# A change to a kernel

A Trainium2 kernel in raw Bass. Each change is traced through the code before it is run; then its result is given, and at the end why.

## The inputs

From the reference program:

~~~python
kernel_name = 'mk_decoder_preln_d4_seqx_r8_42da43'
~~~

The reference program's inputs, by name, type and shape:

~~~text
x: float32 [128, 64, 128]
ctx_1024: float32 [128, 64, 128]
mask_Bx1xSxS2_bf0: bool [128, 1, 64, 64]
L0_attn_Wq: float32 [128, 128]
L0_attn_Wk: float32 [128, 128]
L0_attn_Wv: float32 [128, 128]
L0_attn_Wo: float32 [128, 128]
L0_attn_bo: float32 [128]
L0_attn_Aq: float32 [16, 128]
L0_attn_Bq: float32 [128, 16]
L0_attn_Ak: float32 [16, 128]
L0_attn_Bk: float32 [128, 16]
L0_attn_Av: float32 [16, 128]
L0_attn_Bv: float32 [128, 16]
L0_attn_Ao: float32 [16, 128]
L0_attn_Bo: float32 [128, 16]
L0_xattn_w_q: float32 [128, 128]
L0_xattn_b_q: float32 [128]
L0_xattn_w_k: float32 [128, 128]
L0_xattn_b_k: float32 [128]
L0_xattn_w_v: float32 [128, 128]
L0_xattn_b_v: float32 [128]
L0_xattn_w_o: float32 [128, 128]
L0_xattn_b_o: float32 [128]
L0_ffn_gate_weight: float32 [64, 128]
L0_ffn_e_bias: float32 [64]
L0_ffn_w1: float32 [64, 64, 128]
L0_ffn_w2: float32 [64, 128, 64]
L0_ffn_w3: float32 [64, 64, 128]
L0_ffn_shared_gate: float32 [128, 128]
L0_ffn_shared_up: float32 [128, 128]
L0_ffn_shared_down: float32 [128, 128]
L1_attn_qkv_w: float32 [384, 128]
L1_attn_qkv_b: float32 [384]
L1_attn_proj_w: float32 [128, 128]
L1_attn_proj_b: float32 [128]
L1_attn_rel_pos_emb: float32 [255, 128]
L1_xattn_Wq: float32 [128, 128]
L1_xattn_bq: float32 [128]
L1_xattn_Wk: float32 [128, 128]
L1_xattn_bk: float32 [128]
L1_xattn_Wv: float32 [128, 128]
L1_xattn_bv: float32 [128]
L1_xattn_gamma: float32 [128]
L1_xattn_beta: float32 [128]
L1_ffn_w_gate: float32 [512, 128]
L1_ffn_w_up: float32 [512, 128]
L1_ffn_w_down: float32 [128, 512]
L2_attn_wq: float32 [128, 128]
L2_attn_wk: float32 [32, 128]
L2_attn_wv: float32 [32, 128]
L2_attn_wo: float32 [128, 128]
L2_xattn_wq: float32 [128, 128]
L2_xattn_wk: float32 [128, 128]
L2_xattn_wv: float32 [128, 128]
L2_xattn_wo: float32 [128, 128]
L2_xattn_bo: float32 [128]
L2_ffn_gate_w: float32 [16, 128]
L2_ffn_up_w: float32 [16, 512, 128]
L2_ffn_up_b: float32 [16, 512]
L2_ffn_gw: float32 [16, 512, 128]
L2_ffn_gb: float32 [16, 512]
L2_ffn_down_w: float32 [16, 128, 512]
L2_ffn_down_b: float32 [16, 128]
L2_ffn_sh_gate_w: float32 [256, 128]
L2_ffn_sh_up_w: float32 [256, 128]
L2_ffn_sh_down_w: float32 [128, 256]
L3_attn_Wq: float32 [128, 128]
L3_attn_bq: float32 [128]
L3_attn_Wk: float32 [8, 128]
L3_attn_Wv: float32 [8, 128]
L3_attn_bv: float32 [8]
L3_attn_Wo: float32 [128, 128]
L3_attn_bo: float32 [128]
L3_xattn_wq_w: float32 [128, 128]
L3_xattn_wq_b: float32 [128]
L3_xattn_wk_w: float32 [128, 128]
L3_xattn_wk_b: float32 [128]
L3_xattn_wv_w: float32 [128, 128]
L3_xattn_wv_b: float32 [128]
L3_xattn_wo_w: float32 [128, 128]
L3_xattn_wo_b: float32 [128]
L3_xattn_ln_g: float32 [128]
L3_xattn_ln_b: float32 [128]
L3_ffn_Wq: float32 [128, 128]
L3_ffn_Wk: float32 [128, 128]
L3_ffn_Wv: float32 [128, 128]
L3_ffn_Wo: float32 [128, 128]
L3_ffn_g1: float32 [128]
L3_ffn_b1: float32 [128]
L3_ffn_g2: float32 [128]
L3_ffn_b2: float32 [128]
L3_ffn_Wg: float32 [128, 8]
L3_ffn_W1: float32 [8, 128, 64]
L3_ffn_W2: float32 [8, 64, 128]
~~~

## The kernel

This version passes the check below. Parts that the changes do not touch are left out, as marked.

~~~python
from contextlib import ExitStack, contextmanager
import numpy as np
import concourse.bass as bass
from concourse import mybir
F32 = mybir.dt.float32
U8 = mybir.dt.uint8
U32 = mybir.dt.uint32
I32 = mybir.dt.int32
BF16 = mybir.dt.bfloat16
ALU = mybir.AluOpType
ACT = mybir.ActivationFunctionType
AX = mybir.AxisListType
P = 128
D = 128
S = 64
B = 128
T = B * S
TILES = T // P
QUADS = TILES // 4
QW = 4 * P
HEADS = 16
HD = D // HEADS
GROUPS = 4
GH = HEADS // GROUPS
# ... lines 25 to 27 left out
ATTENTIONS = ["L0_attn", "L0_xattn", "L1_attn", "L1_xattn", "L2_attn", "L2_xattn", "L3_attn", "L3_xattn", "L3_ffn"]
NA = len(ATTENTIONS)
CROSS = {"L0_xattn", "L1_xattn", "L2_xattn", "L3_xattn"}
SCALES = {a: HD ** -0.5 for a in ATTENTIONS}
SCALES["L1_xattn"] = 1.0
SCALES["L3_xattn"] = 1.0 / (float(np.float32(np.sqrt(np.float16(HD)))) + 1e-8)
OUT_BIAS = {"L0_attn", "L0_xattn", "L1_attn", "L2_xattn", "L3_attn", "L3_xattn"}
POST_NORM = {"L1_xattn": 0, "L3_xattn": 1}
QUERY_BIAS = {"L0_xattn", "L1_attn", "L1_xattn", "L3_attn", "L3_xattn"}
KEY_BIAS = {"L0_xattn", "L1_attn", "L1_xattn", "L3_xattn"}
VALUE_BIAS = {"L0_xattn", "L1_attn", "L1_xattn", "L3_attn", "L3_xattn"}
# ... lines 39 to 138 left out
    k.e_added = new("e_added")
    k.e_sindex = new("e_sindex")
    k.e_sig = new("e_sig")
    k.e_gated = new("e_gated")
    k.e_h3 = new("e_h3")
    k.e_hid = new("e_hid")
    k.e_xT = new("e_xT")
    k.e_h1 = new("e_h1")
    k.e_w_ready = [new(f"e_w{b}") for b in range(4)]
    k.e_x_ready = [new(f"e_x{b}") for b in range(4)]
def large_experts_semaphores(k, new):
    k.r_scoreT = new("r_scoreT")
    k.r_logitT = new("r_logitT")
    k.c_io = new("c_io")
    k.c_zero = new("c_zero")
    k.c_chain = new("c_chain")
    k.c_psum = new("c_psum")
    k.c_chain2 = new("c_chain2")
    k.c_total = new("c_total")
    k.g_biased = new("g_biased")
    k.g_index = new("g_index")
    k.g_xT_psum = new("g_xT_psum")
    k.g_col = new("g_col")
    k.g_scaled = new("g_scaled")
    k.g_added = [new("g_added0"), new("g_added1")]
    k.g_sindex = new("g_sindex")
    k.g_y = new("g_y")
    k.g_silu = new("g_silu")
    k.g_up = new("g_up")
    k.g_hid = new("g_hid")
    k.g_xT = new("g_xT")
    k.g_gate = new("g_gate")
    k.g_w_ready = [new("g_w0"), new("g_w1")]
    k.g_x_ready = [new("g_x0"), new("g_x1")]
class Kernel:
    pass
@contextmanager
def phase(k, *makers):
    handles = []
    k.phases += 1
    def new(name):
        handles.append(k.nc.alloc_semaphore(name=f"{name}_phase{k.phases}"))
        return handles[-1]
    for semaphores in makers:
        semaphores(k, new)
    yield
    k.nc.clear_and_free_semaphores(handles)
    k.nc.all_engine_barrier()
def tile_pipeline(eng, step, depth, count=TILES, unroll=2):
    lead = -(-depth // unroll) * unroll
    rounds = count // unroll
    for it in range(lead):
        step(it, it % unroll, count)
    with eng.Fori(lead // unroll, rounds) as group:
        for u in range(unroll):
            step(unroll * group + u, u, None)
    for it in range(unroll * rounds, count + depth - 1):
        step(it, it % unroll, count)
def ends_free(it, par):
    return it - par + 2
def active(it, back, ends):
    return ends is None or 0 <= it - back < ends
def positive(value):
    return not isinstance(value, int) or value > 0
NB = 3
def attention_semaphores(k, new):
    k.ctx_loaded = new("ctx_loaded")
    k.loads_passed = new("loads_passed")
    k.mv_part = new("mv_part")
    k.mean_done = new("mean_done")
    k.mv_done = new("mv_done")
    k.var_done = new("var_done")
    k.rstd_done = new("rstd_done")
    k.nmr_done = new("nmr_done")
    k.xn_done = new("xn_done")
    k.held_done = new("held_done")
    k.bias_done = new("bias_done")
    k.front_psum = new("front_psum")
    k.mT_done = new("mT_done")
    k.kT_done = new("kT_done")
# ... lines 219 to 225 stand in the diff
    k.s2_psum = new("s2_psum")
# ... lines 227 to 233 stand in the diff
    k.v_done = new("v_done")
    k.o_psum = new("o_psum")
# ... lines 236 to 242 stand in the diff
    k.post_sum = new("post_sum")
    k.post_mv_part = new("post_mv_part")
    k.post_mean_done = new("post_mean_done")
    k.post_mv_done = new("post_mv_done")
    k.post_var_done = new("post_var_done")
    k.post_rstd_done = new("post_rstd_done")
    k.post_nmr_done = new("post_nmr_done")
    k.post_scaled = new("post_scaled")
    k.post_gained = new("post_gained")
    k.post_done = new("post_done")
def depth_of(name):
    return {"L1_xattn": 11, "L3_xattn": 9}.get(name, 7)
def post_back(name):
    return {"L1_xattn": 8, "L3_xattn": 6}[name]
def upto(it, back, ends, count=TILES):
    if ends is None:
        return it - back + 1
    return max(0, min(count, it - back + 1))
def wait(eng, sem, value):
    if positive(value):
        eng.wait_ge(sem, value)
def fronts(name, it, ends):
    last = TILES + (1 if name == "L3_xattn" else 3)
    return it if ends is None else min(last, it)
def values_read(k, name):
    return k.v_raw if name == "L1_xattn" else k.v_done
def scores_read(k, name):
    return k.guard_done if name == "L1_xattn" else k.exp_done
def head_pos(g, h):
    return (g % 2) * 512 + (g // 2) * GH * S + h * S
def attention_loads(k, sp, name):
    if name not in CROSS:
        return
    def passed(sem, value):
        if positive(value):
            sp.wait_ge(sem, value)
# ... lines 279 to 285 stand in the diff
            passed(k.z_stored, 32 * upto(it - 1, 6, ends))
            passed(k.y_read, upto(it, 6, ends))
            for b in range(2):
                sp.dma_start(k.z_dram[bass.ds((it - 6) * P + S * b, S), :]
                              .rearrange("s c -> (s c)").rearrange("(h q d) -> q h d", h=HEADS, d=HD),
                             k.o[S * b:S * b + S, par, :].rearrange("p (h d) -> p h d", d=HD)
                             ).then_inc(k.z_stored, 16)
        if name == "L1_xattn" and active(it, 7, ends):
            passed(k.z_loaded, 16 * upto(it - 1, 7, ends))
            passed(k.z_stored, 32 * upto(it - 1, 6, ends))
            passed(k.post_sum, upto(it - 2, 8, ends))
            sp.dma_start(k.z[:, (par - 7) % NB, :], k.z_dram[bass.ds((it - 7) * P, P), :]).then_inc(k.z_loaded, 16)
    tile_pipeline(sp, step, depth_of(name), unroll=NB)
def attention_pool(k, pool, name):
    nc = k.nc
    a = ATTENTIONS.index(name)
    stream = k.held if name == "L3_ffn" else k.x
    masks = k.key_scale[:, a, :].rearrange("p (h o) -> p h o", o=1).broadcast_to([P, GH, P])
    def step(it, par, ends):
        if active(it, 1, ends):
            xt = stream[:, bass.ds((it - 1) * P, P)]
            buf = (par - 1) % NB
            pool.wait_ge(k.xn_done, upto(it - 1, 0, ends))
            if name in POST_NORM:
                kept = k.held[:, bass.ds((it - 1) * P, P)]
                if name == "L3_xattn":
                    nc.gpsimd.tensor_tensor(kept, k.xn[:, buf, :], k.bo[:, a, :], ALU.add).then_inc(k.held_done, 1)
                else:
                    nc.gpsimd.tensor_copy(kept, k.xn[:, buf, :]).then_inc(k.held_done, 1)
                nc.gpsimd.tensor_tensor(xt, xt, k.post_gain[:, 2 * POST_NORM[name] + 1, :],
                                        ALU.add).then_inc(k.bias_done, 1)
            elif name in OUT_BIAS:
                nc.gpsimd.tensor_tensor(xt, xt, k.bo[:, a, :], ALU.add).then_inc(k.bias_done, 1)
        if active(it, 2, ends):
            buf = (par - 2) % NB
            pool.wait_ge(k.kT_done, upto(it, 2, ends))
            wait(pool, k.s2_psum, upto(it - 1, 4, ends))
            kT = k.kT[:, buf, :].rearrange("p (o n) -> p o n", o=1).broadcast_to([P, GH, P])
            nc.gpsimd.tensor_tensor(k.kblock[:, buf, :, :], kT, masks, ALU.mult).then_inc(k.kblock_done, 1)
        if active(it, 0, ends):
            pool.wait_ge(k.mv_done, upto(it, 0, ends))
            nc.gpsimd.tensor_tensor(k.vareps[:, par, 0:1], k.meanvar[:, par, 1:2], k.eps[:, 0:1],
                                    ALU.add).then_inc(k.var_done, 1)
            pool.wait_ge(k.var_done, upto(it, 0, ends))
            nc.gpsimd.tensor_tensor(k.rstd[:, par, 0:1], k.vareps[:, par, 0:1], k.half_power[:, 0:1],
                                    ALU.pow).then_inc(k.rstd_done, 1)
            pool.wait_ge(k.rstd_done, upto(it, 0, ends))
            if name == "L1_xattn":
                wait(pool, k.v_raw, upto(it, 3, ends))
            nc.gpsimd.tensor_tensor(k.nmr[:, par, 0:1], k.negmean[:, par, 0:1], k.rstd[:, par, 0:1],
                                    ALU.mult).then_inc(k.nmr_done, 1)
        if name == "L1_xattn" and active(it, 3, ends):
            buf = par
            if not active(it, 0, ends):
                pool.wait_ge(k.v_raw, upto(it, 3, ends))
            nc.gpsimd.tensor_scalar(k.v_high[:, :], k.v_sum[:, buf, :], 0.0, None, ALU.max).then_inc(k.v_high_done, 1)
            nc.gpsimd.tensor_scalar(k.v_low[:, :], k.v_sum[:, buf, :], 0.0, None, ALU.min).then_inc(k.v_low_done, 1)
            pool.wait_ge(k.v_high_done, upto(it, 3, ends))
            pool.wait_ge(k.v_low_done, upto(it, 3, ends))
            wait(pool, k.o_psum, upto(it - 1, 5, ends))
            nc.gpsimd.tensor_tensor(value_block(k, buf), heads_of(k.v_low[:, :]), heads_of(k.v_high[:, :]),
                                    ALU.add).then_inc(k.v_done, 1)
        if name in POST_NORM and active(it, post_back(name), ends):
            buf = (par - post_back(name)) % NB
            pool.wait_ge(k.post_mv_done, upto(it, post_back(name), ends))
            nc.gpsimd.tensor_tensor(k.vareps[:, buf, 1:2], k.post_meanvar[:, buf, 1:2], k.eps[:, 0:1],
                                    ALU.add).then_inc(k.post_var_done, 1)
            pool.wait_ge(k.post_var_done, upto(it, post_back(name), ends))
            nc.gpsimd.tensor_tensor(k.rstd[:, buf, 1:2], k.vareps[:, buf, 1:2], k.half_power[:, 0:1],
                                    ALU.pow).then_inc(k.post_rstd_done, 1)
            pool.wait_ge(k.post_rstd_done, upto(it, post_back(name), ends))
            nc.gpsimd.tensor_tensor(k.nmr[:, buf, 1:2], k.negmean[:, buf, 1:2], k.rstd[:, buf, 1:2],
                                    ALU.mult).then_inc(k.post_nmr_done, 1)
    tile_pipeline(pool, step, depth_of(name), unroll=NB)
def heads_of(ap):
    return ap.rearrange("p (g h d) -> p g h d", g=GROUPS, h=GH)
def value_block(k, buf):
    v = k.vblock[:, buf, :].rearrange("p (g u d) -> p g u d", g=GROUPS, d=HD)
    return v[:, :, 0:GH * GH:GH + 1, :]
def attention_pe(k, pe, name):
    nc = k.nc
    a = ATTENTIONS.index(name)
    wq, wk, wv, wo = (k.attn_w[:, a, m, :] for m in range(4))
    cross = name in CROSS
    softmax = name != "L3_xattn"
    added = name in MASK_ROWS or name == "L1_attn"
    low, high = (0, 1), (2, 3)
    pick = k.ident if name == "L1_attn" else k.ident_bf[:, :]
    def added_to_queries(c):
# ... lines 375 to 382 stand in the diff
            for b in range(2):
                mm = nc.tensor.matmul(
                    k.s1[S * b:S * b + S, g % 2, (g // 2) * GH * S:(g // 2 + 1) * GH * S],
                    k.qT[rows, buf, S * b:S * b + S], k.kblock[rows, buf, :, S * b:S * b + S],
                    start=not added, stop=not added or groups == high, tile_position=(32 * g, S * b))
        return mm
    def key_scores(buf, h, groups, first):
        for g in groups:
            rows = slice(32 * g, 32 * g + 32)
            for b in range(2):
                mm = nc.tensor.matmul(
                    k.s2[S * b:S * b + S, g % 2, (g // 2) * GH * S + h * S:(g // 2) * GH * S + (h + 1) * S],
                    k.kblock[rows, buf, h, S * b:S * b + S], k.qT[rows, buf, S * b:S * b + S],
                    start=not softmax or (first and h == 0), stop=not softmax, tile_position=(32 * g, S * b))
        return mm
    def less_max(buf, h, groups):
        for g in groups:
            rows = slice(32 * g, 32 * g + 32)
            for b in range(2):
# ... lines 402 to 408 stand in the diff
        for g in range(GROUPS):
            at = head_pos(g, h)
            lhsT = (k.vblock[rows, buf, 32 * (GH * g + h):32 * (GH * g + h) + 32] if weights == "values"
                    else k.consts[rows, C_ONES + 32 * h:C_ONES + 32 * h + 32])
            mm = nc.tensor.matmul(k.ps_o[32 * g:32 * g + 32, b, col:col + S], lhsT, k.probT[rows, buf, at:at + S],
                                  start=h == 0, stop=h == GH - 1, tile_position=(S * b, 32 * g))
# ... lines 415 to 420 stand in the diff
            wait(pe, k.kT_done, upto(it, 3, ends))
            if softmax:
                wait(pe, k.mT_done, upto(it, 5, ends))
        if active(it, 2, ends):
            if cross:
                pe.wait_ge(k.ctx_loaded, 16 * upto(it, 2, ends))
            nc.tensor.matmul(k.ps_q, wq, k.xnT[:, b2, :], start=True, stop=True)
            mm = nc.tensor.matmul(k.ps_k, wk, k.ctxT[:, b2, :] if cross else k.xnT[:, b2, :], start=True, stop=True)
# ... lines 429 to 442 stand in the diff
            if added:
                for c in range(2):
                    nc.tensor.matmul(k.s1[:, c, :], pick, added_to_queries(c), start=True, stop=False)
        if score2:
            pe.wait_ge(k.kblock_done, upto(it, 4, ends))
            wait(pe, scores_read(k, name), upto(it, 5, ends))
            if added:
                for c in range(2):
                    nc.tensor.matmul(k.s2[:, c, :], pick, added_to_keys(c), start=True, stop=False)
        if score1:
            mm = query_scores(b3, low)
# ... lines 454 to 473 stand in the diff
            wait(pe, k.v_done, upto(it, 5, ends))
        if score1 or score2:
            pe.wait_ge(k.first_rows, it - 2 if softmax else it - 3)
        if score1:
            query_scores(b3, high).then_inc(k.s1_psum, 1)
# ... lines 479 to 519 stand in the diff
    a = ATTENTIONS.index(name)
    softmax = name != "L3_xattn"
    stream = k.held if name == "L3_ffn" else k.x
    def step(it, par, ends):
        b1, b2, b3, b4, b5, b6 = ((par - back) % NB for back in range(1, 7))
        front = active(it, 1, ends) or active(it, 2, ends) or (softmax and active(it, 4, ends))
        if front:
            act.wait_ge(k.front_psum, fronts(name, it, ends))
        if softmax and active(it, 4, ends):
            nc.scalar.activation(k.mT[:, b4, :], k.ps_mT, ACT.Copy).then_inc(k.mT_done, 1)
        if active(it, 2, ends):
            wait(act, k.s2_psum, upto(it, 5, ends))
            if name in QUERY_BIAS:
                nc.scalar.activation(k.qT[:, b2, :], k.ps_q, ACT.Identity, bias=k.bqk[:, a, 0:1])
            else:
                nc.scalar.activation(k.qT[:, b2, :], k.ps_q, ACT.Copy)
            if name in KEY_BIAS:
                nc.scalar.activation(k.kT[:, b2, :], k.ps_k, ACT.Identity, bias=k.bqk[:, a, 1:2]).then_inc(k.kT_done, 1)
            else:
                nc.scalar.activation(k.kT[:, b2, :], k.ps_k, ACT.Copy).then_inc(k.kT_done, 1)
        if active(it, 1, ends):
            if name == "L3_ffn":
                nc.scalar.activation(k.xnT[:, b1, :], k.ps_xT, ACT.Identity, scale=k.norm_cols[:, 0:1],
                                     bias=k.norm_cols[:, 1:2]).then_inc(k.xT_done, 1)
# ... lines 544 to 554 stand in the diff
            wait(act, k.o_psum, upto(it, 7, ends))
            nc.scalar.activation(k.probT[:, b4, :], k.s2.rearrange("p c n -> p (c n)"), ACT.Exp).then_inc(
                k.guard_done if name == "L1_xattn" else k.exp_done, 1)
        if name == "L3_xattn" and active(it, 5, ends):
            act.wait_ge(k.o_psum, upto(it, 5, ends))
            nc.scalar.activation(k.oT[:, b5, :].rearrange("p (b q) -> p b q", b=2), k.ps_o[:, :, 0:S],
                                 ACT.Copy).then_inc(k.on_done, 1)
        if active(it, 0, ends):
            act.wait_ge(k.nmr_done, upto(it, 0, ends))
            if name in POST_NORM:
                wait(act, k.held_done, upto(it - 3, 0, ends))
            nc.scalar.activation(k.xn[:, par, :], stream[:, bass.ds(it * P, P)], ACT.Identity, scale=k.rstd[:, par, 0:1],
                                 bias=k.nmr[:, par, 0:1]).then_inc(k.xn_done, 1)
        if name in POST_NORM:
            back = post_back(name) + 1
            if active(it, back, ends):
                buf = (par - back) % NB
                act.wait_ge(k.post_nmr_done, upto(it, back, ends))
                nc.scalar.activation(k.post[:, buf, :], k.post[:, buf, :], ACT.Identity, scale=k.rstd[:, buf, 1:2],
                                     bias=k.nmr[:, buf, 1:2]).then_inc(k.post_scaled, 1)
    tile_pipeline(act, step, depth_of(name), unroll=NB)
def attention_dve(k, dve, name):
    nc = k.nc
    a = ATTENTIONS.index(name)
    softmax = name != "L3_xattn"
    stream = k.held if name == "L3_ffn" else k.x
    def post_sums(it, par, ends):
        back = post_back(name)
        buf = (par - back) % NB
        post, kept = k.post[:, buf, :], k.held[:, bass.ds((it - back) * P, P)]
        dve.wait_ge(k.held_done, upto(it, back, ends))
        wait(dve, k.post_done, upto(it, back + 3, ends))
        if name == "L1_xattn":
# ... lines 588 to 594 stand in the diff
        dve.wait_ge(k.post_mv_part, upto(it, back, ends))
        nc.vector.memset(k.pause[:, 1:2], 0.0)
        nc.vector.bn_aggr(k.post_meanvar[:, buf, 0:2], k.post_stats[:, buf, :]).then_inc(k.post_mean_done, 1)
        dve.wait_ge(k.post_mean_done, upto(it, back, ends))
        nc.vector.tensor_scalar(k.negmean[:, buf, 1:2], k.post_meanvar[:, buf, 0:1], -1.0, None,
                                ALU.mult).then_inc(k.post_mv_done, 1)
    def post_finish(it, par, ends):
        back = post_back(name) + 2
        buf = (par - back) % NB
        post, xt = k.post[:, buf, :], k.x[:, bass.ds((it - back) * P, P)]
        dve.wait_ge(k.post_scaled, upto(it, back, ends))
        nc.vector.tensor_tensor(post, post, k.post_gain[:, 2 * POST_NORM[name], :], ALU.mult).then_inc(k.post_gained, 1)
        dve.wait_ge(k.post_gained, upto(it, back, ends))
        dve.wait_ge(k.bias_done, upto(it, back, ends))
        nc.vector.tensor_tensor(xt, xt, post, ALU.add).then_inc(k.post_done, 1)
    def step(it, par, ends):
        b1, b2, b3, b4, b5, b6 = ((par - back) % NB for back in range(1, 7))
        if active(it, 0, ends):
            wait(dve, k.nmr_done, upto(it, 3, ends))
            nc.vector.bn_stats(k.stats[:, par, :], stream[:, bass.ds(it * P, P)]).then_inc(k.mv_part, 1)
            dve.wait_ge(k.mv_part, upto(it, 0, ends))
            nc.vector.memset(k.pause[:, 0:1], 0.0)
            nc.vector.bn_aggr(k.meanvar[:, par, 0:2], k.stats[:, par, :]).then_inc(k.mean_done, 1)
            dve.wait_ge(k.mean_done, upto(it, 0, ends))
            nc.vector.tensor_scalar(k.negmean[:, par, 0:1], k.meanvar[:, par, 0:1], -1.0, None,
                                    ALU.mult).then_inc(k.mv_done, 1)
        if name in POST_NORM:
            if active(it, post_back(name), ends):
                post_sums(it, par, ends)
            if active(it, post_back(name) + 2, ends):
                post_finish(it, par, ends)
        elif active(it, 6, ends):
# ... lines 627 to 633 stand in the diff
            spread = k.rowmax[:, b3, :].rearrange("p (f c r) -> p c f r", f=2, c=2)[:, :, :, 0:GH]
            heads = k.s1.rearrange("p c (f h s) -> p c f h s", f=2, h=GH)
            nc.vector.tensor_reduce(spread, heads, AX.X, ALU.max).then_inc(
# ... lines 637 to 643 stand in the diff
            else:
                nc.vector.tensor_tensor(value_block(k, b3), heads_of(k.ps_v), heads_of(bias),
                                        ALU.add).then_inc(k.v_done, 1)
        if name == "L3_xattn" and active(it, 4, ends):
            mask = k.mask_raw[:, bass.ds((it - 4) * (S // 4), S // 4)].bitcast(U8)
            nc.vector.tensor_scalar(k.maskadd[:, b4, :], mask, LOWEST, -LOWEST, ALU.mult,
                                    ALU.mult).then_inc(k.mask_done, 1)
            dve.wait_ge(k.mask_done, upto(it, 4, ends))
            dve.wait_ge(k.s2_psum, upto(it, 4, ends))
            add = k.maskadd[:, b4, :].rearrange("p (h s) -> p h s", h=1).broadcast_to([P, HEADS, S])
            nc.vector.tensor_tensor(k.probT[:, b4, :].rearrange("p (h s) -> p h s", h=HEADS),
                                    k.s2.rearrange("p c (h s) -> p (c h) s", s=S), add, ALU.add).then_inc(k.exp_done, 1)
        if name == "L1_xattn" and active(it, 3, ends):
            dve.wait_ge(k.max_raw, upto(it, 3, ends))
            spread = k.rowmax[:, b3, :].rearrange("p (g r) -> p g r", g=GROUPS)[:, :, 0:GH]
            nc.vector.tensor_scalar(spread, spread, LOWEST / 3, None, ALU.max).then_inc(k.max_done, 1)
        if name == "L1_xattn" and active(it, 4, ends):
            dve.wait_ge(k.guard_done, upto(it, 4, ends))
            nc.vector.tensor_scalar(k.probT[:, b4, :], k.probT[:, b4, :], 0.0, None, ALU.max).then_inc(k.exp_done, 1)
        if softmax and active(it, 5, ends):
            inv = k.rowinv[:, :].rearrange("p (b q) -> p b q", b=2)
            dve.wait_ge(k.o_psum, upto(it, 5, ends))
            if name == "L1_xattn":
                nc.vector.tensor_scalar(inv, k.ps_o[:, :, S:2 * S], 1e-30, None, ALU.max).then_inc(k.sum_done, 1)
                dve.wait_ge(k.sum_done, upto(it, 5, ends))
                nc.vector.reciprocal(k.rowinv[:, :], k.rowinv[:, :]).then_inc(k.inv_done, 1)
            else:
                nc.vector.reciprocal(inv, k.ps_o[:, :, S:2 * S]).then_inc(k.inv_done, 1)
            dve.wait_ge(k.inv_done, upto(it, 5, ends))
            nc.vector.tensor_tensor(k.oT[:, b5, :].rearrange("p (b q) -> p b q", b=2), k.ps_o[:, :, 0:S], inv,
                                    ALU.mult).then_inc(k.on_done, 1)
    tile_pipeline(dve, step, depth_of(name), unroll=NB)
def relative_bias(k, ps):
    nc, emb, table, tableT = k.nc, k.rel_emb, k.rel_table, k.rel_tableT
    with nc.Block() as block:
        @block.sync
        def _(sp):
            sp.dma_start(emb[:, :, :], k.d["rel_tables"].rearrange("(a p) c -> p a c", p=P)).then_inc(k.rel_in, 16)
            sp.wait_ge(k.rel_T, 1)
            sp.dma_start(k.rel_dram, tableT[:, :]).then_inc(k.rel_out, 16)
            sp.wait_ge(k.rel_out, 16)
        @block.vector
        def _(dve):
            dve.wait_ge(k.rel_in, 16)
            for a in range(4):
                for c in range(2):
                    heads = emb[:, a, :].rearrange("p (f c h d) -> p c f h d", f=2, c=2, h=GH)[:, c, :, :, :]
                    nc.vector.tensor_reduce(table[:, a, 8 * c:8 * c + 8].rearrange("p (f h) -> p f h", f=2), heads, AX.X,
                                            ALU.add).then_inc(k.rel_sum, 1)
        @block.tensor
        def _(pe):
            pe.wait_ge(k.rel_sum, 8)
            for a in range(4):
                nc.tensor.transpose(ps[0:HEADS, 1, a * P:(a + 1) * P], table[:, a, :],
                                    k.ident).then_inc(k.rel_psum, 1)
        @block.scalar
        def _(act):
            act.wait_ge(k.rel_psum, 4)
            nc.scalar.activation(tableT[:, :], ps[0:HEADS, 1, 0:4 * P], ACT.Copy).then_inc(k.rel_T, 1)
def relative_rows(k, sp):
    for row in range(S):
        for bias, first in [(k.relpos, 0), (k.relposT, 2 * P)]:
            at = first + P - 1 - row
            sp.dma_start(bias[row:row + 1, :].rearrange("p (h s) -> p h s", h=HEADS),
                         k.rel_dram[:, at:at + S].rearrange("h (o s) -> o h s", o=1)).then_inc(k.rel_rows, 16)
    sp.wait_ge(k.rel_rows, 16 * 2 * S)
    for bias in [k.relpos, k.relposT]:
        sp.dma_start(bias[S:P, :], bias[0:S, :]).then_inc(k.rel_rows, 16)
    sp.wait_ge(k.rel_rows, 16 * (2 * S + 2))
def relative_mask(k):
    nc = k.nc
    with nc.Block() as block:
        @block.vector
        def _(dve):
            for bias, c in [(k.relpos, C_FUTURE), (k.relposT, C_FUTURE_T)]:
                future = k.consts[:, c:c + S].rearrange("p (o s) -> p o s", o=1).broadcast_to([P, HEADS, S])
                heads = bias[:, :].rearrange("p (h s) -> p h s", h=HEADS)
                nc.vector.tensor_tensor(heads, heads, future, ALU.add).then_inc(k.rel_masked, 1)
            dve.wait_ge(k.rel_masked, 2)
def pool_pause(k, pool, done, column, t):
    if positive(t):
# ... lines 725 to 727 left out
class Count:
    def __init__(self, tile, length):
        self.before, self.length, self.passed = tile * length, length, 0
    def next(self):
        self.passed += 1
        assert self.passed <= self.length
        return self.before + self.passed
# ... lines 735 to 755 left out
def bitlinear_weights(k, ps):
    nc = k.nc
    with nc.Block() as block:
# ... lines 759 to 762 left out
        def _(dve):
# ... lines 764 to 769 left out
            nc.vector.tensor_copy(k.ident_bf[:, :], k.ident).then_inc(k.bw_sum, 1)
# ... lines 771 to 786 left out
        def _(pe):
            pe.wait_ge(k.bw_sum, 1)
            pe.wait_ge(k.bw_chain, 3)
            nc.tensor.matmul(ps[:, 0, 0:3], k.ones[:, :], k.bit_sum[:, 0:3], start=True, stop=True).then_inc(k.bw_psum, 1)
def bitlinear_pass(k, ps, m):
# ... lines 792 to 800 left out
    with nc.Block() as block:
# ... lines 802 to 808 left out
        def _(dve):
            def step(it, par, ends):
                if active(it, 0, ends):
                    quad_stats(k, dve, m, k.x, it, par)
                if active(it, 1, ends):
# ... lines 814 to 831 left out
                    assert count.passed == HL
# ... lines 833 to 838 left out
                if active(it, 0, ends):
# ... lines 840 to 856 left out
                    assert count.passed == QL
# ... lines 858 to 880 left out
        def _(pe):
# ... lines 882 to 897 left out
            def step(it, par, ends):
                if active(it, 1, ends):
                    t, b = it - 1, 1 - par
                    pe.wait_ge(k.b_xT, t + 1)
                    for q in range(4):
# ... lines 903 to 908 left out
                        elif positive(HL * (t - 1) + 4):
# ... lines 910 to 955 left out
def dense_moe_pass(k, ps, m):
# ... lines 957 to 961 left out
    with nc.Block() as block:
# ... lines 963 to 969 left out
        def _(dve):
            def gate(t, b):
# ... lines 972 to 1012 left out
                assert count.passed == GL
# ... lines 1014 to 1041 left out
        def _(pe):
            def transposes(t, q):
# ... lines 1044 to 1046 left out
                for c in range(4):
                    mm = nc.tensor.transpose(hT_bank(q)[:, c * P:(c + 1) * P], k.m_h[q][:, c * P:(c + 1) * P], k.ident)
# ... lines 1049 to 1057 left out
            def step(it, par, ends):
# ... lines 1059 to 1070 left out
                if active(it, 0, ends):
# ... lines 1072 to 1076 left out
                    for q in range(4):
                        mm = nc.tensor.transpose(ps[:, 7, q * P:(q + 1) * P], k.q_xn[:, par, q * P:(q + 1) * P], k.ident)
# ... lines 1079 to 1144 left out
def shared_pass(k, ps, m, r):
# ... lines 1146 to 1152 left out
    with nc.Block() as block:
# ... lines 1154 to 1179 left out
        def _(dve):
# ... lines 1181 to 1183 left out
            def route(t, b):
# ... lines 1185 to 1256 left out
                assert count.passed == CL
# ... lines 1258 to 1295 left out
        def _(pe):
            def step(it, par, ends):
# ... lines 1298 to 1322 left out
                if active(it, 0, ends):
# ... lines 1324 to 1326 left out
                    for q in range(4):
                        mm = nc.tensor.transpose(ps[:, 7, q * P:(q + 1) * P], k.q_xn[:, par, q * P:(q + 1) * P], k.ident)
# ... lines 1329 to 1382 left out
    chunk, earlier = k.consts[:, C_CHUNK:C_CHUNK + P], k.consts[:, C_EARLIER:C_EARLIER + P]
# ... lines 1384 to 1446 left out
def find_slots(k, ps, r):
    nc = k.nc
    E, NB = r.E, r.NB
# ... lines 1450 to 1533 left out
def small_experts(k, ps, r):
# ... lines 1535 to 1549 left out
    with nc.Block() as block:
# ... lines 1551 to 1619 left out
        def _(pe):
            def step(it, u, ends):
                par = u % 2
                if active(it, 3, ends):
# ... lines 1624 to 1627 left out
                    nc.tensor.transpose(ps[:, 4, 0:P], xe[:, v, 0:D], k.ident).then_inc(k.e_xT_psum, 1)
# ... lines 1629 to 1658 left out
def large_experts(k, ps, r):
# ... lines 1660 to 1675 left out
    with nc.Block() as block:
# ... lines 1677 to 1759 left out
        def _(pe):
            def step(it, u, ends):
                par = u % 2
                if active(it, 2, ends):
# ... lines 1764 to 1768 left out
                    for q in range(4):
                        mm = nc.tensor.transpose(ps[:, 4, q * P:(q + 1) * P], xg[:, b, q, 0:D], k.ident)
# ... lines 1771 to 1840 left out
def build(nc, d, stages):
    k = Kernel()
    k.nc, k.d, k.phases = nc, d, 0
    with ExitStack() as ctx:
# ... lines 1845 to 1853 left out
        k.key_scale = sb("key_scale", [P, NA, GH])
        k.bv = sb("bv", [P, NA, D])
        k.bo = sb("bo", [P, NA, D])
        k.ctxT = sb("ctxT", [P, NB, P])
# ... lines 1858 to 1867 left out
        k.xnT = sb("xnT", [P, NB, P])
        k.qT = sb("qT", [P, NB, P])
        k.kT = sb("kT", [P, NB, P])
        k.kblock = sb("kblock", [P, NB, GH, P])
        k.vblock = sb("vblock", [P, NB, HEADS * GH * HD])
# ... lines 1873 to 1878 left out
        k.oT = sb("oT", [P, NB, P])
# ... lines 1880 to 1894 left out
        k.ones = sb("ones", [P, P])
# ... lines 1896 to 1985 left out
        ps = ctx.enter_context(nc.psum_tensor("ps", [P, 8, 512], F32))
        k.ident = k.consts[:, C_ID:C_ID + P]
# ... lines 1988 to 1994 left out
        k.ps_y = ps[:, 7, 0:128]
        k.ps_v = ps[:, 7, 128:256]
# ... lines 1997 to 2001 left out
        with nc.Block() as block:
# ... lines 2003 to 2016 left out
            def _(pool):
                nc.gpsimd.memset(k.half_power[:, :], -0.5).then_inc(k.made, 1)
                nc.gpsimd.memset(k.ones[:, :], 1.0).then_inc(k.made, 1)
# ... lines 2020 to 2031 left out
            def _(dve):
# ... lines 2033 to 2037 left out
                for a, name in enumerate(ATTENTIONS):
                    heads = k.consts[:, C_HEAD:C_HEAD + GH]
                    nc.vector.tensor_scalar(k.key_scale[:, a, :], heads, SCALES[name], None, ALU.mult).then_inc(k.lora_done, 1)
                nc.vector.tensor_copy(k.ident_bf[:, :], k.ident).then_inc(k.lora_done, 1)
# ... lines 2042 to 2105 left out
def constants():
# ... lines 2107 to 2109 left out
    for h in range(GH):
        c[:, C_HEAD + h] = (p // HD) % GH == h
# ... lines 2112 to 2115 left out
    for h in range(GH):
# ... lines 2117 to 2127 left out
def lay_out(i):
    z = np.zeros((D,), np.float32)
    zz = np.zeros((D, D), np.float32)
    qkv, b3 = i["L1_attn_qkv_w"], i["L1_attn_qkv_b"]
    def rep(w, times):
        return np.repeat(w.reshape(-1, HD, *w.shape[1:]), times, axis=0).reshape(-1, *w.shape[1:])
    weights = [
# ... lines 2135 to 2144 left out
    bq = [z, i["L0_xattn_b_q"], b3[0:D], i["L1_xattn_bq"], z, z, i["L3_attn_bq"], i["L3_xattn_wq_b"], z]
    bk = [z, i["L0_xattn_b_k"], b3[D:2 * D], i["L1_xattn_bk"], z, z, z, i["L3_xattn_wk_b"], z]
    bv = [z, i["L0_xattn_b_v"], b3[2 * D:], i["L1_xattn_bv"], z, z, rep(i["L3_attn_bv"], 16), i["L3_xattn_wv_b"], z]
    bo = [i["L0_attn_bo"], i["L0_xattn_b_o"], i["L1_attn_proj_b"], z, z, i["L2_xattn_bo"], i["L3_attn_bo"],
          i["L3_xattn_wo_b"], z]
    return {
# ... lines 2151 to 2175 left out
        "ctxT": i["ctx_1024"].reshape(T, D).T,
        "consts": constants(),
        "attn_w": np.stack([np.stack(w) for w in weights]).transpose(2, 0, 1, 3),
# ... lines 2179 to 2188 left out
STAGES = ["L0_attn", "L0_xattn", "L0_ffn", "L1_attn", "L1_xattn", "L1_ffn", "L2_attn", "L2_xattn", "L2_ffn",
# ... lines 2190 to 2201 left out
~~~

## The check

Each version is built for the chip and then run in the instruction-level simulator with its race detector on. The run must end, and the outputs must be finite and agree with the reference within bounds. A version can fail by a data race, a semaphore race, a deadlock, NaN or inf, wrong values, a read of memory that it has not written, or a refusal by the build. The simulator fills memory that was never written with NaN and refuses most reads of bytes that still belong to an earlier tile. The race detector takes semaphore waits and drains, with what follows from them, as order. Queue order serves between TensorE's matmuls and transposes, except in the row-tile case below; on another engine it does not order a compute instruction's write after an earlier compute instruction's read, whatever the distance. It also counts as data races, when nothing orders them, two engines on one PSUM bank and 32-partition quadrant, reads included; two matmuls from different row tiles of one tiling mode into one bank and quadrant; and two Pool instructions in which different Q7 cores both read or both write the same 16 partitions, the cores being counted from each operand's start partition. A wait on an engine's compute instruction covers its earlier compute instructions. Most reads of SBUF or PSUM bytes last written under another tensor's name are refused, padding included.

## Change 1, to the kernel above

~~~diff
--- before.py
+++ after.py
@@ -219,7 +219,6 @@
     k.xT_done = new("xT_done")
     k.kblock_done = new("kblock_done")
     k.first_rows = new("first_rows")
-    k.low_maxes = new("low_maxes")
     k.s1_psum = new("s1_psum")
     k.max_done = new("max_done")
     k.max_raw = new("max_raw")
@@ -227,7 +226,7 @@
     k.exp_done = new("exp_done")
     k.guard_done = new("guard_done")
     k.mask_done = new("mask_done")
-    k.v_psum = new("v_psum")
+    k.yv_psum = new("yv_psum")
     k.v_raw = new("v_raw")
     k.v_high_done = new("v_high_done")
     k.v_low_done = new("v_low_done")
@@ -236,7 +235,6 @@
     k.sum_done = new("sum_done")
     k.inv_done = new("inv_done")
     k.on_done = new("on_done")
-    k.y_psum = new("y_psum")
     k.y_read = new("y_read")
     k.z_stored = new("z_stored")
     k.z_loaded = new("z_loaded")
@@ -279,7 +277,7 @@
             sp.sem_inc(k.loads_passed, 1)
     def step(it, par, ends):
         if active(it, 0, ends):
-            passed(k.v_psum, upto(it, 3, ends))
+            passed(k.yv_psum, it - 2)
             passed(k.ctx_loaded, 16 * upto(it - 1, 0, ends))
             sp.dma_start(k.ctxT[:, par, :], k.d["ctxT"][:, bass.ds(it * P, P)]).then_inc(k.ctx_loaded, 16)
         if name == "L1_xattn" and active(it, 6, ends):
@@ -375,8 +373,6 @@
         return k.relpos[:, 512 * c:512 * c + 512] if name == "L1_attn" else k.mask_rows[:, MASK_ROWS[name], 0, :]
     def added_to_keys(c):
         return k.relposT[:, 512 * c:512 * c + 512] if name == "L1_attn" else k.mask_rows[:, MASK_ROWS[name], 1, :]
-    def barrier():
-        nc.tensor.matmul(k.ps_y[:, 0:1], k.ident, k.ident[:, 0:1], start=True, stop=True)
     def query_scores(buf, groups):
         for g in groups:
             rows = slice(32 * g, 32 * g + 32)
@@ -402,7 +398,7 @@
                 mm = nc.tensor.matmul(
                     k.s2[S * b:S * b + S, g % 2, (g // 2) * GH * S + h * S:(g // 2) * GH * S + (h + 1) * S],
                     k.consts[rows, C_PICK + S * h:C_PICK + S * h + S], k.mT[rows, buf, S * b:S * b + S],
-                    start=False, stop=groups == high and h == GH - 1, tile_position=(32 * g, S * b))
+                    start=False, stop=groups == low and h == GH - 1, tile_position=(32 * g, S * b))
         return mm
     def mix(weights, col, buf, h, b):
         rows = slice(S * b, S * b + S)
@@ -415,6 +411,23 @@
         return mm
     def step(it, par, ends):
         b1, b2, b3, b4, b5, b6 = ((par - back) % NB for back in range(1, 7))
+        score1 = softmax and active(it, 3, ends)
+        score2 = active(it, 4, ends)
+        mixes = active(it, 5, ends)
+        mm = None
+        if active(it, 3, ends) or active(it, 6, ends):
+            wait(pe, values_read(k, name), upto(it, 4, ends))
+            wait(pe, k.y_read, upto(it, 7, ends))
+        if active(it, 6, ends):
+            pe.wait_ge(k.on_done, upto(it, 6, ends))
+            if name == "L1_xattn":
+                mm = nc.tensor.transpose(k.ps_y, k.oT[:, b6, :], k.ident)
+            else:
+                mm = nc.tensor.matmul(k.ps_y, k.oT[:, b6, :], wo, start=True, stop=True)
+        if active(it, 3, ends):
+            mm = nc.tensor.matmul(k.ps_v, k.ctxT[:, b3, :] if cross else k.xnT[:, b3, :], wv, start=True, stop=True)
+        if mm is not None:
+            mm.then_inc(k.yv_psum, 1)
         mm = None
         wait(pe, k.xT_done, upto(it, 2, ends))
         if ends is not None:
@@ -429,14 +442,11 @@
         if active(it, 1, ends):
             pe.wait_ge(k.xn_done, upto(it, 1, ends))
             mm = nc.tensor.transpose(k.ps_xT, k.xn[:, b1, :], k.ident)
-        if softmax and active(it, 4, ends):
+        if softmax and score2:
             pe.wait_ge(k.max_done, upto(it, 4, ends))
             mm = nc.tensor.transpose(k.ps_mT, k.rowmax[:, b4, :], k.ident)
         if mm is not None:
             mm.then_inc(k.front_psum, 1)
-        score1 = softmax and active(it, 3, ends)
-        score2 = active(it, 4, ends)
-        mixes = active(it, 5, ends)
         if score1:
             wait(pe, k.max_done, upto(it, 4, ends))
             pe.wait_ge(k.kblock_done, upto(it, 3, ends))
@@ -454,20 +464,12 @@
         if score2:
             for h in range(GH):
                 mm = key_scores(b4, h, high, first=not added)
+            if softmax:
+                pe.wait_ge(k.mT_done, upto(it, 4, ends))
+                for h in range(GH):
+                    mm = less_max(b4, h, high)
         if score1 or score2:
             mm.then_inc(k.first_rows, 1)
-        if active(it, 6, ends):
-            pe.wait_ge(k.on_done, upto(it, 6, ends))
-            wait(pe, values_read(k, name), upto(it, 4, ends))
-            wait(pe, k.y_read, upto(it, 7, ends))
-            if name == "L1_xattn":
-                nc.tensor.transpose(k.ps_y, k.oT[:, b6, :], k.ident).then_inc(k.y_psum, 1)
-            else:
-                nc.tensor.matmul(k.ps_y, k.oT[:, b6, :], wo, start=True, stop=True).then_inc(k.y_psum, 1)
-        elif score1 or score2:
-            wait(pe, values_read(k, name), upto(it, 4, ends))
-            wait(pe, k.y_read, upto(it, 7, ends))
-            barrier()
         if mixes:
             wait(pe, k.exp_done, upto(it, 5, ends))
             wait(pe, k.on_done, upto(it, 6, ends))
@@ -479,41 +481,16 @@
         if score2:
             for h in range(GH):
                 mm = key_scores(b4, h, low, first=False)
-            if not softmax:
-                mm.then_inc(k.s2_psum, 1)
-        if score2 and softmax:
-            pe.wait_ge(k.mT_done, upto(it, 4, ends))
-        for h in range(GH):
-            if score2 and softmax:
-                mm = less_max(b4, h, low)
-            if mixes:
-                mix("values", 0, b5, h, 1)
-        if score2 and softmax:
-            mm.then_inc(k.low_maxes, 1)
-        if active(it, 3, ends):
-            wait(pe, k.y_read, upto(it, 6, ends))
-            wait(pe, values_read(k, name), upto(it, 4, ends))
-            nc.tensor.matmul(k.ps_v, k.ctxT[:, b3, :] if cross else k.xnT[:, b3, :], wv, start=True,
-                             stop=True).then_inc(k.v_psum, 1)
-        elif score2 and softmax:
-            wait(pe, k.y_read, upto(it, 6, ends))
-            wait(pe, values_read(k, name), upto(it, 4, ends))
-            barrier()
-        if score2 and softmax:
-            pe.wait_ge(k.low_maxes, upto(it, 4, ends))
-        for h in range(GH):
-            if score2 and softmax:
-                mm = less_max(b4, h, high)
-            if mixes:
-                last = mix("values", 0, b5, h, 0)
-        if score2 and softmax:
+            if softmax:
+                for h in range(GH):
+                    mm = less_max(b4, h, low)
             mm.then_inc(k.s2_psum, 1)
         if mixes:
-            if softmax:
+            for weights, col in [("values", 0), ("ones", S)] if softmax else [("values", 0)]:
                 for h in range(GH):
                     for b in range(2):
-                        last = mix("ones", S, b5, h, b)
-            last.then_inc(k.o_psum, 1)
+                        mm = mix(weights, col, b5, h, b)
+            mm.then_inc(k.o_psum, 1)
     tile_pipeline(pe, step, depth_of(name), unroll=NB)
 def attention_act(k, act, name):
     nc = k.nc
@@ -544,11 +521,11 @@
             else:
                 nc.scalar.activation(k.xnT[:, b1, :], k.ps_xT, ACT.Copy).then_inc(k.xT_done, 1)
         if name == "L1_xattn" and active(it, 6, ends):
-            act.wait_ge(k.y_psum, upto(it, 6, ends))
+            act.wait_ge(k.yv_psum, it - 2)
             wait(act, k.z_stored, 32 * upto(it, 9, ends))
             nc.scalar.activation(k.o[:, b6, :], k.ps_y, ACT.Copy).then_inc(k.y_read, 1)
         if name not in VALUE_BIAS and active(it, 3, ends):
-            act.wait_ge(k.v_psum, upto(it, 3, ends))
+            act.wait_ge(k.yv_psum, it - 2)
             nc.scalar.activation(value_block(k, b3), heads_of(k.ps_v), ACT.Copy).then_inc(k.v_done, 1)
         if softmax and active(it, 4, ends):
             act.wait_ge(k.s2_psum, upto(it, 4, ends))
@@ -588,7 +565,7 @@
             dve.wait_ge(k.z_loaded, 16 * upto(it, back, ends))
             nc.vector.tensor_tensor(post, k.z[:, buf, :], kept, ALU.add).then_inc(k.post_sum, 1)
         else:
-            dve.wait_ge(k.y_psum, upto(it, back, ends))
+            dve.wait_ge(k.yv_psum, it - 2)
             nc.vector.tensor_tensor(post, kept, k.ps_y, ALU.add).then_inc(k.y_read, 1)
         dve.wait_ge(k.post_sum if name == "L1_xattn" else k.y_read, upto(it, back, ends))
         nc.vector.bn_stats(k.post_stats[:, buf, :], post).then_inc(k.post_mv_part, 1)
@@ -627,7 +604,7 @@
             xt = stream[:, bass.ds((it - 6) * P, P)]
             if name in OUT_BIAS:
                 dve.wait_ge(k.bias_done, upto(it, 6, ends))
-            dve.wait_ge(k.y_psum, upto(it, 6, ends))
+            dve.wait_ge(k.yv_psum, it - 2)
             nc.vector.tensor_tensor(xt, xt, k.ps_y, ALU.add).then_inc(k.y_read, 1)
         if softmax and active(it, 3, ends):
             dve.wait_ge(k.s1_psum, upto(it, 3, ends))
@@ -637,7 +614,7 @@
                 k.max_raw if name == "L1_xattn" else k.max_done, 1)
         if name in VALUE_BIAS and active(it, 3, ends):
             bias = k.bv[:, a, :]
-            dve.wait_ge(k.v_psum, upto(it, 3, ends))
+            dve.wait_ge(k.yv_psum, it - 2)
             if name == "L1_xattn":
                 wait(dve, k.v_done, upto(it, 6, ends))
                 nc.vector.tensor_tensor(k.v_sum[:, b3, :], k.ps_v, bias, ALU.add).then_inc(k.v_raw, 1)
~~~

### Trace

1. Hunks in order.
- Semaphores: `low_maxes`, `v_psum` and `y_psum` go, `yv_psum` comes.
- SP: the wait before reloading `ctxT[:, par, :]` becomes `passed(k.yv_psum, it - 2)`.
- PE: `barrier()` (a write to `ps_y`) goes.
- `less_max`: `stop` moves from the high groups to the low ones (`s2`, two banks).
- PE step head: one block now issues the `ps_y` product and the `ps_v` product, with one `yv_psum` increment on the last.
- PE front: `score1`, `score2`, `mixes` are computed earlier.
- PE: `less_max(b4, h, high)` now directly follows the high `key_scores`, before `first_rows`. The old `y` block and its barrier go.
- PE: low `key_scores`, then low `less_max`, then `s2_psum`; mixes run "values" then "ones", then `o_psum`. The old `v` block, with its `wait(pe, k.y_read, upto(it, 6, ends))`, goes.
- ACT and DVE: five waits become `yv_psum >= it - 2`, ahead of reads of `ps_y` and `ps_v`.

2. Count of `yv_psum`. The block increments when `active(it, 3)` or `active(it, 6)`. With TILES = 64 these cover it = 3..66 and 6..69, together 3..69 with no gap. At it = 3 the value is 1 = it - 2; at it = 30 it is 28; at it = 69 it is 67. When both products run, `mm` is the `ps_v` product, later in queue than `ps_y`, so the wait covers both. In the tail `mm` is the `ps_y` one. The count agrees at every user. For SP, it = 0..2 gives values at or below 0 and `positive` skips them.

3. Are the operands at the step head ready? `xnT[:, b3, :]` of tile it - 3 was covered at step it - 1 by `wait(pe, k.xT_done, upto(it, 2, ends))`, which there asks for it - 2 completions. `ctxT` of tile it - 3 was covered at step it - 1 by `16 * upto(it, 2, ends)`. `oT` of tile it - 6 is covered by `on_done`. Reload of slot it % 3 in `ctxT` waits for `yv_psum` it - 2, whose matmul read tile it - 3. All closed.

4. Can the head block deadlock? It asks for `values_read` through tile it - 4, `y_read` through tile it - 7 and `on_done` through tile it - 6. Each is produced in step it - 1 of ACT or DVE, from PE increments of step it - 1. `mT_done` for tile it - 4 is the first ACT work after `front_psum`, which PE has already raised. No cycle.

5. Row tiles in `s2`. Groups 0 and 2 share bank 0 of `s2`, and groups 1 and 3 bank 1. The new order is keys high, maxes high, `first_rows` increment, `pe.wait_ge(k.first_rows, it - 2 ...)`, keys low, maxes low. Within each half a bank sees one row tile only: `less_max` has `tile_position=(32 * g, S * b)`, like `key_scores`. The half boundary has the semaphore wait. At it = 4 it asks for 2, and increments happened at it = 3 and 4. The next tile's writes wait for `exp_done` or `guard_done`, which follow `s2_psum`. The lost `low_maxes` wait is not needed by this order.

6. Accumulation in `s2`. With no added rows, the high keys at h = 0 start and clear the bank's bits on their quadrants; h = 1..3 write clear columns; the high maxes add onto set bits; the low keys land on clear bits and overwrite; the low maxes add. With added rows, the full-bank `pick` matmul starts and all the rest add. Sums are the same as before, apart from order. For L3_xattn every key matmul starts for itself and nothing accumulates.

7. Mixes. `ps_o[..., b, ...]` gives bank b to row tile S*b only, so no two row tiles share a bank. "values" h = 0 starts and later h add; "ones" h = 0 starts again, clearing bits of finished columns but not data. No later "values" matmul adds there. Closed.

8. Bank 7. `k.ps_y = ps[:, 7, 0:128]` and `k.ps_v = ps[:, 7, 128:256]`: one bank, all four quadrants. PE's writes at step it + 1 wait for `values_read` through tile it - 3 and for `y_read` through tile it - 6, so writes against earlier reads are ordered. The open question is the two reads inside one step: does anything put one before the other?

9. L0_attn is in neither `VALUE_BIAS` nor `POST_NORM`. At it = 6:
- PE issues y for tile 0 and v for tile 3, and `yv_psum` becomes 4.
- DVE: `dve.wait_ge(k.yv_psum, it - 2)`, then `nc.vector.tensor_tensor(xt, xt, k.ps_y, ALU.add).then_inc(k.y_read, 1)`.
- ACT: `act.wait_ge(k.yv_psum, it - 2)`, then `nc.scalar.activation(value_block(k, b3), heads_of(k.ps_v), ACT.Copy).then_inc(k.v_done, 1)`.
Both are released by the same value 4.

10. Is there an indirect order? ACT's other waits before its read at it = 6 are `front_psum` 6 and `s2_psum` through tile 1. PE's increment of `front_psum` to 6 follows waits on `max_done` through tile 2 and `y_read` through `upto(6, 7)` = 0; `max_done` 3 comes from DVE step 5, before the y read of step 6. `s2_psum` through tile 1 comes from PE step 5. None contains `y_read` 1. In the other direction, DVE before its y read waits for `nmr_done` through tile 3, `mv_part`, `mean_done` and `bias_done` through tile 0. None follows ACT's read of tile 3's values. So the reads are unordered both ways.

11. In the earlier version the order existed: PE waited `y_read` through tile it - 6 before the v matmul, and ACT's v read waited for `v_psum` after it. That chain went with the removed block. The Trainium skill's page "PSUM — Partial Sum Buffer" says ScalarE and VectorE touching one bank and quadrant at once collide, reads against reads and disjoint columns included. The check counts this as a data race.

12. Other stages. L2_attn, L2_xattn and L3_ffn have the same ACT and DVE pair. L1_xattn has it mirrored: ACT reads `ps_y` into `k.o` and DVE reads `ps_v` into `v_sum`. Stages with both reads on DVE (L0_xattn, L1_attn, L3_attn, L3_xattn) touch the bank from one reading engine only.

13. Weighing: counts, slots, accumulation and row tiles hold. The single fault is the unordered pair of bank 7 reads, first met in L0_attn at it = 6 and repeated each step through it = 66. It does not depend on timing for an ordering-based detector. The forecast is a data race of the PSUM bank kind.

Verdict before the run: it fails with a data race (chance of passing: 4 in 100).

### Result

The version failed with a data race.

~~~text
PsumBankConflict: PSUM bank conflict (core 0): Activation READ(ps) and the earlier DVE READ(ps) both use PSUM bank 7, partitions 0-31, and nothing orders them: the earlier instruction is DVE instruction #60 and engine Activation is only synchronized with DVE instructions through #55.
Prior Instruction I-2871 : DVE TensorTensor wait:S[yv_psum_phase1]>=4 out=[dt.float32@x_res_set:[[8192, 128], [1, 128]]] in=[dt.float32@x_res_set:[[8192, 128], [1, 128]], dt.float32@ps_set+3584:[[4096, 128], [1, 128]]] op=AluOpType.add  update:S[y_read_phase1]++1
Current Instruction I-2650 : ACT Activation wait:S[yv_psum_phase1]>=4 out=[dt.float32@vblock_set:[[1536, 128], [128, 4], [40, 4], [1, 8]]] in=[dt.float32@ps_set+3712:[[4096, 128], [1, 128]], 0, 1, 0] func=ActivationFunctionType.Copy  update:S[v_done_phase1]++1
~~~

## Trying a fix

Steps 8 to 11 already found this fault: DVE #60 reads `ps_y` and the Activation reads `ps_v`, both released by `yv_psum` 4 in bank 7, while Activation knows DVE only through #55. A `y_read` wait restores the order; step 12's mirrored `L1_xattn` pair needs one too.

~~~diff
--- before.py
+++ after.py
@@ -526,4 +526,5 @@
             nc.scalar.activation(k.o[:, b6, :], k.ps_y, ACT.Copy).then_inc(k.y_read, 1)
         if name not in VALUE_BIAS and active(it, 3, ends):
+            wait(act, k.y_read, upto(it, 6, ends))
             act.wait_ge(k.yv_psum, it - 2)
             nc.scalar.activation(value_block(k, b3), heads_of(k.ps_v), ACT.Copy).then_inc(k.v_done, 1)
@@ -618,4 +619,5 @@
             if name == "L1_xattn":
                 wait(dve, k.v_done, upto(it, 6, ends))
+                wait(dve, k.y_read, upto(it, 6, ends))
                 nc.vector.tensor_tensor(k.v_sum[:, b3, :], k.ps_v, bias, ALU.add).then_inc(k.v_raw, 1)
             else:
~~~

The values read now follows the same step's `ps_y` read, on ACT in four stages and on DVE in `L1_xattn`. At it = 6 the count asked for is 1; earlier steps skip the wait. The new risk is a deadlock, but each `y_read` needs only the PE head block and the other reader's previous step, so no cycle closes. The next `y_read` increment follows a PE wait on the values read. A second, hidden fault remains possible. Chance of passing: 88 in 100.

The patched version passed the check.

The pass confirms that the two waits close the race in every stage and that no deadlock follows; the patched version was not run on a chip. It cures the fault by putting the two reads of bank 7 in one order; what stands behind the wait in the same queue is held with it. The `L1_xattn` hunk was not tested alone. The forecast's "needs only the PE head block and the other reader's previous step" is false: `y_read` also follows `bias_done` or `z_stored` where used.

## Why change 1 failed

The rule comes from the check: two engines on one PSUM bank and 32-partition quadrant race, reads included. Before the change, PE's `y_read` wait ahead of the v product protected the pair. By the Trainium skill's PSUM page, a chip would be harmed when the reads overlap: `PSUM_COLLISION` is raised and colliding reads mostly return wrong data.

The trace in hindsight. The forecast was right. Step 9 decided it, with step 10 excluding an indirect order and step 11 naming the lost chain; these three hold. Recounted: both products run for it = 6 to 66, `yv_psum` equals it - 2 from 3 to 69, and ACT's `s2_psum` wait at it = 6 covers tiles 0 and 1. Steps 5 to 7 lean on the bank placement of `s2` and `ps_o`, whose definitions are left out. The pass of the patched version, which adds only the two waits, settles for the simulator the doubts of steps 2 to 7 on counts, deadlock, row tiles and accumulation. The `L1_xattn` pair of step 12 follows from the code, but no run showed it failing.

To carry over. When two engines access the same 32-partition quadrant of one PSUM bank, reads included, find what orders one access behind the other, even for disjoint columns. Merging the semaphores of two matmul results in that bank is one way to lose that order.
